# A change to a kernel

A Trainium2 kernel in raw Bass for eight cores. Each change is traced through the code before it is run; then its result is given, and at the end why.

## The inputs

From the reference program:

~~~python
kernel_name = 'mk_prb_d1_jaxref_1024_12a12c'
~~~

The reference program's inputs, by name, type and shape, before any split over the cores:

~~~text
L0_attn_x: float32 [8, 2048, 1024]
L0_attn_Wq: float32 [1024, 1024]
L0_attn_Wk: float32 [1024, 1024]
L0_attn_Wv: float32 [1024, 1024]
L0_attn_Wproj: float32 [1024, 1024]
L0_attn_lq1: float32 [64]
L0_attn_lk1: float32 [64]
L0_attn_lq2: float32 [64]
L0_attn_lk2: float32 [64]
L0_ffn_gate_w: float32 [8, 1024]
L0_ffn_lb_bias: float32 [8]
L0_ffn_expert_gate_w: float32 [8, 512, 1024]
L0_ffn_expert_up_w: float32 [8, 512, 1024]
L0_ffn_expert_down_w: float32 [8, 1024, 512]
L0_ffn_shared_gate_w: float32 [1024, 1024]
L0_ffn_shared_up_w: float32 [1024, 1024]
L0_ffn_shared_down_w: float32 [1024, 1024]
~~~

## The kernel

This version passes the check below. Parts that the changes do not touch are left out, as marked.

~~~python
import math
import numpy as np
import concourse.bass as bass
import concourse.mybir as mybir
from concourse.alu_op_type import AluOpType as AL
from concourse.bass_utils import run_bass_kernel_spmd
F32 = mybir.dt.float32
BF16 = mybir.dt.bfloat16
I32 = mybir.dt.int32
U32 = mybir.dt.uint32
AF = mybir.ActivationFunctionType
AX = mybir.AxisListType.X
C = 1024
T = 2048
NT = 16
HD = 64
E = 8
NQ = 56
NTILE = 39
# ... lines 20 to 23 left out
SB_LO = 16512
SB_HI = 229368
class Lane:
    def __init__(self, sem):
        self.sem = sem
        self.n = 0
# ... lines 30 to 35 stand in the diff
                continue
# ... lines 37 to 42 stand in the diff
        if not sig:
            self.q.append(fn)
# ... lines 45 to 53 stand in the diff
class Ring:
    def __init__(self, nc, name, depth):
        self.sems = [nc.alloc_semaphore(f"{name}{i}") for i in range(depth)]
        self.cnt = [0] * depth
        self.i = 0
    def _slot(self, lane):
        k = self.i % len(self.sems)
        self.i += 1
        if self.cnt[k]:
            lane.need([(self.sems[k], 16 * self.cnt[k])])
        self.cnt[k] += 1
        return self.sems[k], 16 * self.cnt[k]
    def go(self, lane, out, in_, *toks, **kw):
        lane.need(toks)
        sem, v = self._slot(lane)
        lane.q.append(lambda e: e.dma_start(out, in_, **kw).then_inc(sem, 16))
        return sem, v
    def fn(self, lane, f, *toks):
        lane.need(toks)
        sem, v = self._slot(lane)
        lane.q.append(lambda e: f(e).then_inc(sem, 16))
        return sem, v
    def all(self):
        return [(s, 16 * n) for s, n in zip(self.sems, self.cnt) if n]
class Space:
    def __init__(self, nc, name, lo, hi):
        self.nc, self.name, self.at, self.hi = nc, name, lo, hi
    def take(self, name, shape, dt=F32):
        n = int(np.prod(shape[1:])) * (2 if dt == BF16 else 4)
        t = self.nc.alloc_sbuf_tensor_at(f"{name}", list(shape), dt, offset=self.at).ap()
        self.at += (n + 31) // 32 * 32
        assert self.at <= self.hi, (self.name, name, self.at, self.hi)
        return t
def fl(ap):
    return int(np.prod([s for s in ap.shape[1:]]))
def vw(ap, off, dims, parts=128, p0=0):
    f = fl(ap)
    return bass.AP(ap.tensor, p0 * f + off, [[f, parts]] + dims)
def build_program():
    nc = bass.Bass("TRN2", target_bir_lowering=False)
    def din(name, shape):
        return nc.dram_tensor(name, shape, F32, kind="ExternalInput").ap()
    def dint(name, shape, dt):
        return nc.dram_tensor(name, shape, dt, kind="Internal").ap()
    xloc = din("xloc", [T, C])
    xrem = din("xrem", [NQ, 128, 2048])
    wqkv = din("wqkv", [6, 4, 128, 1024])
# ... lines 101 to 107 left out
    cosd = din("cosd", [128, 16 * HD])
    sind = din("sind", [128, 16 * HD])
# ... lines 110 to 118 left out
    PE = Lane(nc.alloc_semaphore("sPE"))
    V = Lane(nc.alloc_semaphore("sV"))
    S = Lane(nc.alloc_semaphore("sS"))
    G = Lane(nc.alloc_semaphore("sG"))
    SP = Lane(None)
    rings = []
    def ring(name, depth):
        rr = Ring(nc, name, depth)
        rings.append(rr)
        return rr
    psum = nc.alloc_psum_tensor("psum", [128, 8, 512], F32).ap()
    bk = [psum[:, i, :] for i in range(8)]
    psb = psum.bitcast(BF16)
    def bank16(i):
        return psb[:, i, :].rearrange("p (a b) -> p a b", b=128)
    def fence():
        toks = [x.tok for x in (PE, V, S, G)]
        for rr in rings:
            toks += rr.all()
        return toks
    def mm(o, lhsT, rhs, start, stop, *toks, sig=False, skip=False):
        return PE.do(lambda e: e.matmul(o, lhsT, rhs, start=start, stop=stop,
                                        skip_group_check=skip), *toks, sig=sig)
# ... lines 142 to 144 left out
    def tt(lane, o, a, b, op, *toks):
        return lane.do(lambda e: e.tensor_tensor(o, a, b, op), *toks)
    def ts(lane, o, a, s1, s2, op0, op1, *toks):
        if op1 is None:
            return lane.do(lambda e: e.tensor_scalar(o, a, s1, None, op0), *toks)
        return lane.do(lambda e: e.tensor_scalar(o, a, s1, s2, op0, op1), *toks)
    def stt(lane, o, a, s, b, op0, op1, *toks):
        return lane.do(lambda e: e.scalar_tensor_tensor(o, a, s, b, op0, op1), *toks)
    def vcp(o, a, *toks):
        return V.do(lambda e: e.tensor_copy(o, a), *toks)
    def gcp(o, a, *toks):
        return G.do(lambda e: e.tensor_copy(o, a), *toks)
    def scp(o, a, *toks):
        return S.do(lambda e: e.copy(o, a), *toks)
    def act(o, a, func, *toks, **kw):
        return S.do(lambda e: e.activation(o, a, func, **kw), *toks)
    def vsum(o, a, *toks):
        return V.do(lambda e: e.reduce_sum(o, a, axis=AX), *toks)
    def vmax(o, a, *toks):
        return V.do(lambda e: e.tensor_reduce(o, a, AX, AL.max), *toks)
    P = Space(nc, "P", SB_LO, SB_LO + 7 * 1024)
    idb = P.take("idb", [128, 128], BF16)
    ub = P.take("ub", [128, 128], BF16)
    mskb = P.take("mskb", [128, 128], BF16)
    onesb = P.take("onesb", [128, 128], BF16)
    ones32 = P.take("ones32", [128, 128])
    gst = P.take("gst", [128, 8, 17], BF16)
    gw32 = P.take("gw32", [128, 8, 8])
    cpool = P.take("cpool", [128, 4])
    lamneg = P.take("lamneg", [128, 1])
    cs8 = P.take("cs8", [128, 8])
    lb8 = P.take("lb8", [128, 8])
    r8 = P.take("r8", [128, 8])
    wm = P.take("wm", [128, 8])
# ... lines 179 to 185 stand in the diff
    for k, val in enumerate(CONST):
        nc.const_aps.register(F32, val, cpool[:, k:k + 1])
    lo1 = SB_LO + 7 * 1024
    B = Space(nc, "B", lo1, SB_HI)
    wld = [B.take(f"wld{i}", [128, 1024]) for i in range(3)]
    st10 = B.take("st10", [128, 112, 10])
    lo2 = B.at
    xnT = B.take("xnT", [128, 2, 8, T], BF16)
    lo3 = B.at
    wldR = ring("wl", 3)
    wld_free = [None] * 3
    wld_i = [0]
    def wload(src, *toks):
        k = wld_i[0] % 3
        wld_i[0] += 1
# ... lines 201 to 208 stand in the diff
        wld_free[k] = (a, b)
        return a, b
    A = Space(nc, "A1", lo3, SB_HI)
    xr = [A.take(f"xr{i}", [128, C]) for i in range(3)]
# ... lines 213 to 220 stand in the diff
    sqb = A.take("sqb", [128, 512])
    t1b = A.take("t1b", [128, 512])
    t2b = A.take("t2b", [128, 512])
    qrow = [A.take(f"qrow{i}", [128, 2, 512], BF16) for i in range(4)]
    stag = [A.take(f"stag{i}", [128, 4, 2, 256], BF16) for i in range(2)]
# ... lines 226 to 230 left out
    wmn = A.take("wmn", [128, 8])
# ... lines 232 to 236 left out
    cR = ring("c", 6)
    ldx = cR.go(SP, gw32.rearrange("p a b -> p (a b)"), gwd[:, :])
    ldl = cR.go(SP, lb8[:, :], lbd[:, :])
    ldq = cR.go(SP, lq4, lqkd[:, :])
    g0 = G.do(lambda e: e.iota(io_f, [[1, 128]], channel_multiplier=0,
                               allow_small_or_imprecise_dtypes=True))
    g1 = G.do(lambda e: e.iota(io_p, [[0, 128]], channel_multiplier=1,
                               allow_small_or_imprecise_dtypes=True))
    g2 = G.do(lambda e: e.iota(r8[:, :], [[1, 8]], channel_multiplier=0,
                               allow_small_or_imprecise_dtypes=True))
    for k, val in enumerate(CONST):
        V.do(lambda e, k=k, val=val: e.memset(cpool[:, k:k + 1], val))
    V.do(lambda e: e.memset(onesb[:, :], 1.0))
    V.do(lambda e: e.memset(ones32[:, :], 1.0))
    t_id = tt(V, idb[:, :], io_f, io_p, AL.is_equal, g0, g1)
    tt(V, ub[:, :], io_p, io_f, AL.is_lt)
    tk = tt(V, mskb[:, :], io_p, io_f, AL.is_gt)
    ts(V, mskb[:, :], mskb[:, :], -30000.0, None, AL.mult, None, tk)
    ts(V, r8[:, :], r8[:, :], -1.0, 8.0, AL.mult, AL.add, g2)
    tg = vcp(gst[:, :, 0:8], gw32[:, :, :], ldx)
# ... lines 257 to 265 stand in the diff
    xrow_free = [None] * 2
    xT_tok = [None] * NT
    lnT_free = [None, None]
    gl_tok = [None, None]
    ld_x = {}
    def ln_load(t):
# ... lines 272 to 277 stand in the diff
                                                b[:, i * 512:i * 512 + 512]), ld_x[t])
# ... lines 279 to 287 stand in the diff
    def ln_b(t):
        k = t % 2
        hi, lo = ln_hl[t]
        dst = xsR.go(SP, XN[t * 128:t * 128 + 128, :],
                     xrow[k].rearrange("p a b -> p (a b)"), hi, lo)
        for hl in range(2):
            for cci in range(8):
                tk = trp(bank16(3 + hl)[:, cci, :], xrow[k][:, hl, cci * 128:cci * 128 + 128],
                         hi, lo, t_id, lnT_free[hl], sig=cci == 7)
            o = xnT[:, hl, :, t * 128:t * 128 + 128]
            lnT_free[hl] = scp(o, bank16(3 + hl), tk)
        xrow_free[k] = (tk, dst)
        xT_tok[t] = tuple(lnT_free)
    def gate_mm(t):
        n = 0
        gb = bk[7 - t % 2]
        for cci in range(8):
            for hl, g in ((0, 0), (0, 8), (1, 0)):
                tk = mm(gb[:, 0:8], xnT[:, hl, cci, t * 128:t * 128 + 128],
                        gst[:, cci, g:g + 8], n == 0, n == 23, *xT_tok[t], t_set,
                        gl_tok[t % 2], sig=n == 23)
                n += 1
        gl_tok[t % 2] = vcp(lgl[:, t, :], gb[:, 0:8], tk)
    def setup_b():
        tk = tt(V, lsc[:, 0:64], lq4[:, 0:64], lq4[:, 64:128], AL.mult, ldq)
        tk = tt(V, lsc[:, 64:128], lq4[:, 128:192], lq4[:, 192:256], AL.mult)
        tk = vsum(ri8[:, 0, 0:2], lsc.rearrange("p (a b) -> p a b", a=2), tk)
        tk = act(ri8[:, 0, 2:4], ri8[:, 0, 0:2], AF.Exp, tk)
        tk = tt(V, ri8[:, 0, 4:5], ri8[:, 0, 2:3], ri8[:, 0, 3:4], AL.subtract, tk)
        tk = ts(V, lamneg[:, :], ri8[:, 0, 4:5], -1.0, -LAMBDA_INIT, AL.mult, AL.add, tk)
        t_s2 = tk
        for cci in range(8):
            tk = mm(bk[6][:, 0:17], onesb[:, :], gst[:, cci, :], cci == 0, cci == 7,
# ... lines 321 to 345 stand in the diff
        a = vcp(st10[:, 2 * n:2 * n + 2, 0:8], b2[:, :, 0:8], tk)
        vcp(st10[:, 2 * n:2 * n + 2, 8:10], b2[:, :, 16:18])
        rq[n, "st"] = tt(V, st10[:, 2 * n:2 * n + 2, 0:8], st10[:, 2 * n:2 * n + 2, 0:8],
                         b2[:, :, 8:16], AL.add, a)
    rq_at = [0]
    def rq_step():
        n = rq_at[0]
        if n < NQ:
# ... lines 354 to 373 stand in the diff
    vR = ring("v", 2)
    qR = ring("q", 2)
    vrow_free = [None] * 2
    qrow_free = [None] * 4
    stag_free = [None] * 2
# ... lines 379 to 382 left out
    def qkv_mm(s):
        ch, t = divmod(s, 16)
        o = bk[s % 3]
        n = 0
        for cci in range(8):
            for hl, wl in ((0, 0), (0, 1), (1, 0)):
                tk = mm(o, xnT[:, hl, cci, t * 128:t * 128 + 128], wb[ch % 2][:, wl, cci, :],
                        n == 0, n == 23, *(ev.get(s - 3) or ()), *wb_tok[ch, cci // 2], *xT_tok[t], sig=n == 23)
                n += 1
        if t == 15:
            wb_free[ch % 2] = tk
        return tk
    def v_post(s, pe):
        ch, t = divmod(s, 16)
        k = s % 2
        o4 = bk[s % 3].rearrange("p (a b) -> p a b", b=128)
        hi = scp(vrow[k][:, :, 1, :], o4, pe, vrow_free[k])
        lo = tt(V, vrow[k][:, :, 0, :], o4, vrow[k][:, :, 1, :], AL.subtract, hi, vrow_free[k])
        ev[s] = (hi, lo)
        later.append((s + 1, lambda: v_store(s, k, hi, lo)))
    def v_store(s, k, hi, lo):
        ch, t = divmod(s, 16)
        vrow_free[k] = vR.go(SP, VD[t, :, ch * 4:ch * 4 + 4, :, :], vrow[k][:, :, :, :], hi, lo)
    def qk_post(s, pe):
        ch, t = divmod(s, 16)
# ... lines 408 to 419 left out
        x1 = tt(V, t18, o8, cb, AL.mult, pe, small.get("t1"), *cs_lds)
        tt(V, t28[:, :, 0:32], o8[:, :, 32:64], vw(sins, t * 64, [[0, 8], [1, 32]]), AL.mult)
        x2 = tt(V, t28[:, :, 32:64], o8[:, :, 0:32], vw(sins, t * 64 + 32, [[0, 8], [1, 32]]),
                AL.mult)
        ev[s] = (sq, x2)
        x3 = tt(V, t1b[:, :], t1b[:, :], t2b[:, :], AL.add, x1, x2)
        x3 = tt(V, t18, t18, vw(ri8, k2 * 8, [[1, 8], [0, 64]]), AL.mult, x3, a)
        hi = scp(qrow[k3][:, 0, :], t1b[:, :], x3, qrow_free[k3])
        lo = tt(V, qrow[k3][:, 1, :], t1b[:, :], qrow[k3][:, 0, :], AL.subtract, hi)
        small["t1"] = lo
        later.append((s + 3, lambda: qk_tr(s, k3, hi, lo)))
    def qk_tr(s, k3, hi, lo):
        ch, t = divmod(s, 16)
        kb = s % 2
        tb = bank16(3 + kb)
        for h in range(4):
            for hl in range(2):
                tk = trp(tb[:, h * 2 + hl, :], qrow[k3][:, hl, h * 128:h * 128 + 128], hi, lo,
                         trb_free[kb], sig=h == 3 and hl == 1)
        qrow_free[k3] = tk
        pr = (s // 2) % 2
        c0 = (t % 2) * 128
        trb_free[kb] = scp(stag[pr][:, :, :, c0:c0 + 128].rearrange("p a b c -> p (a b) c"), tb,
                           tk, stag_free[pr])
        if t % 2 == 1:
            dd = QD if ch >= 4 else KD
            h0 = (ch % 2) * 4
            dst = bass.AP(dd.tensor, h0 * 2 * 128 * T + (t - 1) * 128,
# ... lines 448 to 455 stand in the diff
    gu_free = [[], [], []]
    ahead = []
    def wq(src, fin):
        if len(ahead) == 3:
            wpop(2)
        ahead.append((fin, *wload(src)))
    def wpop(keep=0):
        while len(ahead) > keep:
            fin, k, tk = ahead.pop(0)
            fin(k, tk)
    def gu_quant(j, g):
        def fin(k, tk):
# ... lines 468 to 485 stand in the diff
        if ch == 0 and t + 4 < NT:
            ln_load(t + 4)
        if ch + 1 < 6 and t % 4 == 0:
            wnext = wload(wqkv[ch + 1, t // 4])
# ... lines 490 to 497 stand in the diff
            gu_free[0] = gu_free[1] = [*x_free, *vrow_free]
        if s in (84, 86, 88, 90):
# ... lines 500 to 512 stand in the diff
        later[:] = [f for f in later if f[0] > s]
        for _, f in now:
            f()
        if ch < 2:
# ... lines 517 to 523 stand in the diff
    dnw = A2.take("dnw", [128, 2, 8, C], BF16)
    sil = [A2.take(f"sil{i}", [128, 512]) for i in range(2)]
    hh = [A2.take(f"hh{i}", [128, 512]) for i in range(2)]
    A2 = Space(nc, "A2t", SB_HI - 8 * 1024 - 24, SB_HI)
    xsb = [A2.take(f"xsb{i}", [128, 512]) for i in range(3)]
    zer = A2.take("zer", [128, 512], BF16)
    RT = Space(nc, "RT", at_rt, at_rt + 32 * 1024)
# ... lines 531 to 544 left out
    io40 = RT.take("rio40", [128, 40])
    til = RT.take("rtil", [128, 8])
    endt = RT.take("rend", [128, 9])
    big = RT.take("rbig", [128, 40, 8])
    e40 = RT.take("re40", [128, 40])
    m40 = RT.take("rm40", [128, 40])
    n40 = RT.take("rn40", [128, 40])
    rt_done = []
# ... lines 553 to 556 left out
    def routing():
        for lane in (G, V, S):
# ... lines 559 to 611 left out
        for _ in range(8):
# ... lines 613 to 621 left out
        vcp(pre.rearrange("p a b -> p (a b)"), bk[7][:, 128:256], pk)
        tk_ = vcp(tot.rearrange("p a b -> p (a b)"), bk[7][:, 256:384], pk)
        d = V.do(lambda e: e.memset(tp[:, 0, :], 0.0))
        for i in range(16):
            d = tt(V, tp[:, i + 1, :], tp[:, i, :], tot[:, i, :], AL.add, d, tk_)
            if i % 6 == 5:
                yield
        for o, k in ((O1, 0), (O2, 1)):
            a = tt(V, L[:, 0:16, :], o[:, 0:16, :], bc_t(wm, 16), AL.mult, wk, rt_done[-1] if k else None)
            rt_done.append(vsum(c12[:, k, :], L[:, 0:16, :], a))
        yield
        a = tt(V, T1[:, 0:16, :].rearrange("p a b -> p (a b)").rearrange("p (a b) -> p a b", b=16),
               vw(tp, 128, [[1, 8], [0, 16]]), vw(io16, 0, [[0, 8], [1, 16]]), AL.is_gt, d, g0)
        a = vsum(til[:, :], T1[:, 0:16, :].rearrange("p a b -> p (a b)").rearrange(
            "p (a b) -> p a b", b=16), a)
        d = V.do(lambda e: e.memset(endt[:, 0:1], 0.0))
        for i in range(8):
            d = tt(V, endt[:, i + 1:i + 2], endt[:, i:i + 1], til[:, i:i + 1], AL.add, d, a)
        yield
        a = ts(V, til[:, :], endt[:, 0:8], 128.0, None, AL.mult, None, d)
        x = tt(V, pre[:, :, :], pre[:, :, :], tp[:, 0:16, :], AL.add)
        x = tt(V, pre[:, :, :], pre[:, :, :], bc_t(til, 16), AL.add, x, a)
        for o, k in ((O1, 0), (O2, 1)):
            a = tt(V, T1[:, 0:16, :], o[:, 0:16, :], pre[:, :, :], AL.mult, x, V.tok)
            a = vsum(q4[:, k * 16:k * 16 + 16], T1[:, 0:16, :], a)
            rt_done.append(vcp(slot[:, k, :], q4[:, k * 16:k * 16 + 16], a))
        yield
        a = tt(V, big[:, :, :], vw(endt, 1, [[0, 40], [1, 8]]), vw(io40, 0, [[1, 40], [0, 8]]),
               AL.is_le, d, gi)
        a = vsum(e40[:, :], big[:, :, :], a)
# ... lines 652 to 665 stand in the diff
    dn_tok = {}
    dn_i = [0]
    def dn_quant():
        i = dn_i[0]
        dn_i[0] += 1
        def fin(k, tk):
            dn_tok[i] = wsplit(k, tk, dnw[:, 0, i, :], dnw[:, 1, i, :], *rt_done)
        wq(wsdn[i], fin)
    zR = ring("z", 2)
    z_i = [0]
    def zero():
        j = z_i[0]
        if j < NTILE:
            z_i[0] += 1
            zR.go(SP, XG[j * 128:j * 128 + 128, :].rearrange("p (a b) -> p a b", b=512),
                  vw(zer, 0, [[0, 4], [1, 512]]), tz[0])
    hT_tok = {}
    gu_last = [None]
    hT_free = [rq[NQ - 1, "pe"]]
# ... lines 685 to 688 left out
    gu_free[2] = [y for x in xrow_free for y in x]
    def gu_step(hf, ic, bl, n):
        j = hf * 8 + ic
        k = n % 2
        c0 = hf * 1024 + bl * 512
# ... lines 694 to 708 left out
        sl = slice(bl * 512, bl * 512 + 512)
        hi = scp(hT[:, ic, 0, sl], hh[k][:, :], b, *hT_free)
        lo = tt(V, hT[:, ic, 1, sl], hh[k][:, :], hT[:, ic, 0, sl], AL.subtract, hi)
# ... lines 712 to 719 left out
    def dn_load(n):
        hf, r = divmod(n, 16)
        co, tl = divmod(r, 8)
# ... lines 723 to 727 left out
        toks = [x for ic in range(8) for bl in range(2) for x in hT_tok[hf, ic, bl]]
# ... lines 729 to 747 left out
    for i in range(2):
        gub.append(nc.alloc_sbuf_tensor_at(f"gub{i}", [128, 8, 2, 1024], BF16,
                                           offset=M0 + i * 48 * 1024).ap())
        dnb.append(nc.alloc_sbuf_tensor_at(f"dnb{i}", [128, 4, 2, 1024], BF16,
                                           offset=M0 + i * 48 * 1024 + 32 * 1024).ap())
# ... lines 753 to 761 left out
    for b, A in enumerate((H0, A3)):
# ... lines 763 to 775 left out
    def head_load(h):
# ... lines 777 to 779 left out
        def go(o, src, *toks):
            return lambda: hd_tok[h].append(hdR.go(SP, o, src, *(hd_free[b] or ()), *toks))
# ... lines 782 to 808 left out
    for hf in range(2):
# ... lines 810 to 849 left out
        for r in range(16):
            co, tl = divmod(r, 8)
            pend = later[:]
            later.clear()
            dn_step(hf, co, tl, hf * 16 + r)
# ... lines 855 to 872 left out
        later.clear()
    while z_i[0] < NTILE:
        zero()
    pe_dn = PE.tok
# ... lines 877 to 884 stand in the diff
    wx_i = [6]
    def expert_piece():
        x, i = divmod(wx_i[0], 6)
        k = wx_i[0] % 2
        wx_i[0] += 1
        if x < E:
            ld = wxR.go(G, wx[:, k, :].rearrange("p (a b) -> p a b", b=1024),
                        bass.AP(wexp.tensor, (x * 12 + 2 * i) * 128 * 1024,
                                [[1024, 128], [128 * 1024, 2], [1, 1024]]), wx_free[k])
            wx_tok.append((x, i, k, ld))
        if len(wx_tok) > 1 or x == E:
            expert_split()
    wx_tok = []
# ... lines 898 to 905 stand in the diff
        b = tt(G, to[:, :, 1, :], src, to[:, :, 0, :], AL.subtract, a)
        wx_free[k] = b
        if i in (3, 5):
            sem = (rd_gu if i == 3 else rd_dn)[x]
            G.need([b])
            G.q.append(lambda e: e.sem_inc(sem, 1))
    A = A3
# ... lines 913 to 921 left out
    A = Space(nc, "A3t", SB_HI - 8 * 1024 - 24, SB_HI)
    xsc = [A.take(f"xsc{i}", [128, 2048], BF16) for i in range(2)]
    f3 = fence()
    G.need(x0_tok)
    G.q.append(lambda e: e.sem_inc(rd_gu[0], 1))
    G.q.append(lambda e: e.sem_inc(rd_dn[0], 1))
    SP.need([pe_dn])
    head_clear(1, pe_dn)
    hd_free[1] = [pe_dn]
    scR = ring("sc", 2)
    sgR = ring("sg", 4)
# ... lines 933 to 938 left out
    def scatter(t):
        k = t % 2
        ld = sc_ld[t]
# ... lines 942 to 961 left out
    def a_s(i):
# ... lines 963 to 965 left out
        c0 = 0 if len(parts) == 2 else parts[0][2]
        for c in range(2):
            for pi, (kt, q0, col, n) in enumerate(parts):
                o = psum[:, b0 + c, col:col + n]
                ks = slice(kt * 128, kt * 128 + 128)
                qsl = slice(qb * 512 + q0, qb * 512 + q0 + n)
                dg = kt >= 4 * qb
                end = c == 1 and pi == len(parts) - 1
# ... lines 974 to 984 left out
    def a_p(i):
        k = i % 3
        parts = items[i][3]
        c0 = 0 if len(parts) == 2 else parts[0][2]
# ... lines 989 to 992 left out
        lo = tt(V, pl[k][:, :, c0:512], p32[k][:, :, c0:512], ph[k][:, :, c0:512], AL.subtract,
                h0, h1)
        p_tok[i] = (h1, lo)
    def a_av(i):
# ... lines 997 to 1001 left out
        for kt, q0, col, n in parts:
            for sub in range(q0 // 128, 4):
                for c in range(2):
# ... lines 1005 to 1008 left out
                    sl = slice(s0, s0 + 128)
                    st = x == 0 and a % 3 == 0
                    end = kt == 4 * qb + sub if sub in (0, 3) else kt == 4 * qb + 1
# ... lines 1012 to 1024 left out
    ep = {}
    def epilogue(i, h, qb, pe):
# ... lines 1027 to 1033 left out
        c0 = scp(ac[:, 0:3, 0:129], av3(4, 3), early, *fr)
# ... lines 1035 to 1038 left out
    def ep_a(i, h, qb, n, k, cs):
        ac, oo = acs[k], oob[k]
        f = 8 * 130
        s0, s1 = vw(ac, 128, [[260, 4]]), vw(ac, 258, [[260, 4]])
# ... lines 1043 to 1067 left out
    def ep_c2(i, h, qb, n, k, r_, hi):
        oo = oob[k]
        for j in range(4):
            sl = slice(j * 128, j * 128 + 128)
            lo = stt(V, obf[k][:, 1, sl], oo[:, j, :], ars[k][:, j:j + 1], obf[k][:, 0, sl],
# ... lines 1073 to 1078 left out
        for hl in range(2):
# ... lines 1080 to 1092 left out
    yb = [C1.take(f"yb{i}", [128, C]) for i in range(2)]
# ... lines 1094 to 1097 left out
    hTm = [C1.take(f"hTm{i}", [128, 2, 4, 128], BF16) for i in range(2)]
    wpb = C1.take("wpb", [128, 8, 2, C], BF16)
    wpl = [C1.take(f"wpl{i}", [128, C]) for i in range(2)]
    oT = [C1.take("oT0", [128, 8, 2, 256], BF16)]
    xgR = ring("xg", 2)
    yR = ring("y", 2)
    gm, dm = {}, {}
    xg_ld = {}
    xgr_free = [None] * 2
    xg_tok = {}
    xt_free = [None, None]
# ... lines 1109 to 1111 left out
    def xg_tr(j):
        k = j % 2
        for hl in range(2):
            for cci in range(8):
                tk = trp(bank16(4 + hl)[:, cci, :], xgr[k][:, hl, cci * 128:cci * 128 + 128],
                         xg_ld[j], xt_free[hl], sig=cci == 7)
            if hl == 0:
                xt_free[0] = scp(xgT[k][:, 0, :, :], bank16(4), tk, gm.get(j - 2))
            else:
                xt_free[1] = vcp(xgT[k][:, 1, :, :], bank16(5), tk, gm.get(j - 2))
        xgr_free[k] = tk
        xg_tok[j] = tuple(xt_free)
    def xg_first():
        m = max(x[0] for x in ep if x[1] == "cp")
        for hl in range(2):
# ... lines 1127 to 1130 left out
        xgr_free[0] = tk
# ... lines 1132 to 1137 left out
    SP.need(f3)
    for i in range(NI):
# ... lines 1140 to 1151 left out
        for _, f in now:
# ... lines 1153 to 1156 left out
            scatter(i // 12)
        if i == NI - 24:
            SP.need(sgR.all())
            xg_load(0)
            xg_load(1)
# ... lines 1162 to 1188 stand in the diff
    def m_gu(j):
# ... lines 1190 to 1195 stand in the diff
            for cci in range(8):
                for hl, wl in ((0, 0), (0, 1), (1, 0)):
                    for g in range(2):
                        x = e.matmul(bk[g], xgT[k][:, hl, cci, :],
                                     gub[p][:, cci, wl, g * 512:g * 512 + 512],
                                     start=cci == 0 and hl == 0 and wl == 0,
# ... lines 1202 to 1210 stand in the diff
        a = act(msl[:, :], bk[0], AF.Silu, tk, mo.get("ms"))
        b = tt(V, mh[:, :], msl[:, :], bk[1], AL.mult, a, tk, mo.get("mh"))
        gt_free[0], gt_free[1] = a, b
        mo["ms"] = b
        hi = scp(hro[k][:, 0, :], mh[:, :], b, mo.get((j - 2, "ht")))
        lo = tt(V, hro[k][:, 1, :], mh[:, :], hro[k][:, 0, :], AL.subtract, hi)
        mo["mh"] = lo
        mo[j, "hl"] = (hi, lo)
# ... lines 1219 to 1237 stand in the diff
            for ic in range(4):
                for hl, wl in ((0, 0), (0, 1), (1, 0)):
                    for co in range(2):
                        x = e.matmul(bk[2 + co], hTm[k][:, hl, ic, :],
                                     dnb[p][:, ic, wl, co * 512:co * 512 + 512],
                                     start=ic == 0 and hl == 0 and wl == 0,
# ... lines 1244 to 1258 stand in the diff
        later.pop(0)[1]()
    od_all = odR.all()
    f4 = fence()
    G.need(f4)
    while wx_i[0] <= 6 * E:
        expert_piece()
    wpR = ring("wp", 2)
    wpl_free = [None, None]
    wp_all = []
    oTR = ring("ot", 2)
    oT_tok = {}
    oT_free = [None, None]
    def o_load(t):
        kk = (t // 2) % 2
        oT_tok[t // 2] = oTR.go(SP, oT[kk].rearrange("p a b c -> p (a b) c"), bass.AP(
# ... lines 1274 to 1281 stand in the diff
        if j == NTILE - 6:
# ... lines 1283 to 1321 stand in the diff
        for i in range(2):
            tks.append(gyR.fn(G, lambda e, i=i: e.indirect_dma_start(
                out=gy[k][i][:, :], out_offset=None, in_=YD[:, :],
                in_offset=bass.IndirectOffsetOnAxis(ap=slot[:, i, t:t + 1], axis=0)), gy_free[k]))
        gy_tok[t] = tks
    def f_mm(t):
        kk = (t // 2) % 2
        k = t % 2
        c0 = (t % 2) * 128
        tks = []
        for co in range(2):
# ... lines 1333 to 1339 stand in the diff
            tks.append(tk)
        oT_free[kk] = tk
        a = stt(V, fx[k][:, :], gy[k][0][:, :], c12[:, 0, t:t + 1], fx[k][:, :], AL.mult, AL.add,
                *gy_tok[t], fx_tok[t])
        a = stt(V, fx[k][:, :], gy[k][1][:, :], c12[:, 1, t:t + 1], fx[k][:, :], AL.mult, AL.add, a)
# ... lines 1345 to 1351 stand in the diff
        fx_free[t % 2] = ouR.go(SP, out[t * 128:t * 128 + 128, :], fx[t % 2][:, :], b)
    f_load(0)
    f_load(1)
    for t in range(NT):
# ... lines 1356 to 1359 left out
        if t + 2 < NT:
            f_load(t + 2)
    for rr in rings:
        SP.need(rr.all())
    with nc.Block("main") as blk:
        blk.tensor(PE.run)
        blk.vector(V.run)
        blk.scalar(S.run)
        blk.gpsimd(G.run)
        blk.sync(SP.run)
    return nc
_CACHE = {}
def _tile(a):
    return a.reshape(-1, 128, a.shape[1])
def _prep_inputs(inputs):
# ... lines 1375 to 1377 left out
    ch = []
    for name in ("Wv", "Wk", "Wq"):
        wt = f[f"L0_attn_{name}"].T
        for co in range(2):
# ... lines 1382 to 1431 left out
~~~

## The check

Each version is built for the chip and then run in the instruction-level simulator with its race detector on. The run must end, and the outputs must be finite and agree with the reference within bounds. A version can fail by a data race, a semaphore race, a deadlock, NaN or inf, wrong values, a read of memory that it has not written, or a refusal by the build. The simulator fills memory that was never written with NaN and refuses most reads of bytes that still belong to an earlier tile.

## Change 1, to the kernel above

~~~diff
--- before.py
+++ after.py
@@ -30,6 +30,8 @@
         self.q = []
         self.seen = {}
         self.tok = None
+        self.waits = set()
+        self.incs = set()
     def need(self, toks):
         for tk in toks:
             if tk is None:
@@ -37,6 +39,7 @@
             h, v = tk
             if self.seen.get(id(h), 0) < v:
                 self.seen[id(h)] = v
+                self.waits.add(len(self.q))
                 self.q.append(lambda e, h=h, v=v: e.wait_ge(h, v))
     def do(self, fn, *toks, sig=True):
         self.need(toks)
@@ -45,9 +48,33 @@
             return None
         self.n += 1
         sem = self.sem
+        self.incs.add(len(self.q))
         self.q.append(lambda e: fn(e).then_inc(sem, 1))
         self.tok = (sem, self.n)
         return self.tok
+    def unless(self, reg, val, q0, n0):
+        part = list(enumerate(self.q))[q0:]
+        self.q = self.q[:q0]
+        waits, incs = self.waits, self.incs
+        n1 = self.n
+        def f(e):
+            with e.If_eq(reg(), val):
+                n = n0
+                for i, fn in part:
+                    if i in waits:
+                        fn(e)
+                    if i in incs:
+                        if n:
+                            e.wait_ge(self.sem, n)
+                        e.sem_inc(self.sem, 1)
+                        n += 1
+                assert n == n1
+            with e.Else():
+                for _, fn in part:
+                    fn(e)
+        self.q.append(f)
+        self.waits = {i for i in waits if i < q0}
+        self.incs = {i for i in incs if i < q0}
     def run(self, e):
         for fn in self.q:
             fn(e)
@@ -179,7 +206,6 @@
     lgl = P.take("lgl", [128, 16, 8])
     c12 = P.take("c12", [128, 2, 16])
     slot = P.take("slot", [128, 2, 16], U32)
-    tabE = P.take("tabE", [128, 40], I32)
     tabN = P.take("tabN", [128, 40], I32)
     tab2 = P.take("tab2", [128, 40], I32)
     CONST = [LN_EPS, RMS_EPS, 64.0 * RMS_EPS, LOG_OML]
@@ -201,8 +227,12 @@
         tk = wldR.go(SP, wld[k][:, :], src, *(wld_free[k] or ()), *toks)
         return k, tk
     def wsplit(k, tk, hi, lo, *toks):
-        a = scp(hi, wld[k].rearrange("p (a b) -> p a b", b=hi.shape[-1])
-                if len(hi.shape) == 3 else wld[k][:, :], tk, *toks)
+        a = wsplit_hi(k, tk, hi, *toks)
+        return wsplit_lo(k, tk, hi, lo, a, *toks)
+    def wsplit_hi(k, tk, hi, *toks):
+        return scp(hi, wld[k].rearrange("p (a b) -> p a b", b=hi.shape[-1])
+                   if len(hi.shape) == 3 else wld[k][:, :], tk, *toks)
+    def wsplit_lo(k, tk, hi, lo, a, *toks):
         src = (wld[k].rearrange("p (a b) -> p a b", b=hi.shape[-1])
                if len(hi.shape) == 3 else wld[k][:, :])
         b = tt(V, lo, src, hi, AL.subtract, a, tk, *toks)
@@ -213,8 +243,8 @@
     vrow = [A.take(f"vrow{i}", [128, 4, 2, 128], BF16) for i in range(2)]
     at_xrow = A.at
     xrow = [A.take(f"xrow{i}", [128, 2, C], BF16) for i in range(2)]
-    xqb = [A.take(f"xqb{i}", [128, 8, 256], BF16) for i in range(4)]
-    xqs = [A.take(f"xqs{i}", [128, 8, 256], BF16) for i in range(4)]
+    xqb = [A.take(f"xqb{i}", [128, 8, 256], BF16) for i in range(5)]
+    xqs = [A.take(f"xqs{i}", [128, 8, 256], BF16) for i in range(3)]
     wb = [A.take(f"wb{i}", [128, 2, 8, 512], BF16) for i in range(2)]
     coss = A.take("coss", [128, 16, HD])
     sins = A.take("sins", [128, 16, HD])
@@ -257,9 +287,11 @@
     tt(V, gst[:, :, 8:16], gw32[:, :, :], gst[:, :, 0:8], AL.subtract, tg)
     V.do(lambda e: e.memset(gst[:, :, 16:17], 1.0))
     t_set = V.tok
-    cR.go(SP, coss.rearrange("p a b -> p (a b)"), cosd[:, :])
-    cs_ld = cR.go(SP, sins.rearrange("p a b -> p (a b)"), sind[:, :])
-    cs_lds = cR.all()
+    cs_lds = []
+    def cs_load():
+        cR.go(SP, coss.rearrange("p a b -> p (a b)"), cosd[:, :])
+        cR.go(SP, sins.rearrange("p a b -> p (a b)"), sind[:, :])
+        cs_lds.extend(cR.all())
     xrR = ring("xr", 3)
     xsR = ring("xs", 2)
     x_free = [None] * 3
@@ -272,6 +304,11 @@
         ld_x[t] = xrR.go(SP, xr[t % 3][:, :], xloc[t * 128:t * 128 + 128, :], x_free[t % 3])
     ln_hl = {}
     def ln_a(t):
+        ln_a1(t)
+        ln_a2(t)
+        ln_a3(t)
+    ln_sc = {}
+    def ln_a1(t):
         b, k = xr[t % 3], t % 2
         for i in range(2):
             tk = V.do(lambda e, i=i: e.bn_stats(lnst[:, k, i * 6:i * 6 + 6],
@@ -279,9 +316,15 @@
         tk = V.do(lambda e: e.bn_aggr(lnmv[:, k, :], lnst[:, k, :]), tk)
         s1 = act(lnr[:, k, 0:1], lnmv[:, k, 1:2], AF.Ln, tk, t_set, bias=LN_EPS)
         s1 = act(lnr[:, k, 0:1], lnr[:, k, 0:1], AF.Exp, s1, scale=-0.5)
+        ln_sc[t] = (s1, tk)
+    def ln_a2(t):
+        b, k = xr[t % 3], t % 2
         xn = ts(V, b[:, :], b[:, :], lnmv[:, k, 0:1], lnr[:, k, 0:1],
-                AL.subtract, AL.mult, s1, tk)
-        hi = scp(xrow[k][:, 0, :], b[:, :], xn, *(xrow_free[k] or ()))
+                AL.subtract, AL.mult, *ln_sc[t])
+        ln_hl[t] = scp(xrow[k][:, 0, :], b[:, :], xn, *(xrow_free[k] or ()))
+    def ln_a3(t):
+        b, k = xr[t % 3], t % 2
+        hi = ln_hl[t]
         lo = tt(V, xrow[k][:, 1, :], b[:, :], xrow[k][:, 0, :], AL.subtract, hi)
         x_free[t % 3] = lo
         ln_hl[t] = (hi, lo)
@@ -321,25 +364,26 @@
                     t_s2, gl_tok[1], sig=cci == 7)
         tk = vcp(ri8[:, 1, :], bk[6][:, 0:8], tk)
         gl_tok[1] = tt(V, cs8[:, :], ri8[:, 1, :], bk[6][:, 8:16], AL.add, tk)
-    xqR = ring("xq", 4)
+    xqR = ring("xq", 5)
     rq = {}
     def rq_load(n):
-        rq[n, "ld"] = xqR.go(G, xqb[n % 4].rearrange("p a b -> p (a b)"), xrem[n],
-                             rq.get((n - 4, "pe")), rq.get((n - 4, "cv")))
+        first = xT_tok[11] if n == 0 else ()
+        rq[n, "ld"] = xqR.go(G, xqb[n % 5].rearrange("p a b -> p (a b)"), xrem[n],
+                             rq.get((n - 5, "pe")), rq.get((n - 5, "cv")), *first)
     def rq_conv(n):
-        rq[n, "cv"] = act(xqs[n % 4][:, :, :], xqb[n % 4][:, :, :], AF.Square, rq[n, "ld"],
-                          rq.get((n - 4, "pe")))
+        rq[n, "cv"] = act(xqs[n % 3][:, :, :], xqb[n % 5][:, :, :], AF.Square, rq[n, "ld"],
+                          rq.get((n - 3, "pe")))
     def rq_mm(n):
-        k = n % 4
+        kb, ks = n % 5, n % 3
         bb = bk[5 + n % 2]
         for i in range(2):
             for cci in range(8):
-                mm(bb[:, i * 32:i * 32 + 17], xqb[k][:, cci, i * 128:i * 128 + 128],
+                mm(bb[:, i * 32:i * 32 + 17], xqb[kb][:, cci, i * 128:i * 128 + 128],
                    gst[:, cci, :], cci == 0, cci == 7, rq[n, "ld"], rq[n, "cv"], rq.get((n - 2, "st")),
                    *gl_tok)
             for cci in range(8):
                 tk = mm(bb[:, i * 32 + 17:i * 32 + 18],
-                        xqs[k][:, cci, i * 128:i * 128 + 128], onesb[:, 0:1],
+                        xqs[ks][:, cci, i * 128:i * 128 + 128], onesb[:, 0:1],
                         cci == 0, cci == 7, sig=cci == 7)
         rq[n, "pe"] = tk
         b2 = bb[:, 0:64].rearrange("p (a b) -> p a b", b=32)
@@ -354,20 +398,22 @@
             rq_load(n)
         if 0 <= n - 2 < NQ:
             rq_conv(n - 2)
-        if 0 <= n - 3 < NQ:
-            rq_mm(n - 3)
+        if 0 <= n - 4 < NQ:
+            rq_mm(n - 4)
         rq_at[0] += 1
     wb_tok = {}
     wb_free = [None, None]
     def w_quant(ch, i):
         w_split(ch, i, *wload(wqkv[ch, i]))
+    def w_center(k, tk):
+        x3 = wld[k].rearrange("p (a b) -> p a b", b=128)
+        a = vsum(wmn[:, :], x3, tk, V.tok)
+        a = ts(V, wmn[:, :], wmn[:, :], -1.0 / 128.0, None, AL.mult, None, a)
+        return tt(V, x3, x3, vw(wmn, 0, [[1, 8], [0, 128]]), AL.add, a)
     def w_split(ch, i, k, tk):
         o = wb[ch % 2]
         if ch < 2:
-            x3 = wld[k].rearrange("p (a b) -> p a b", b=128)
-            a = vsum(wmn[:, :], x3, tk, V.tok)
-            a = ts(V, wmn[:, :], wmn[:, :], -1.0 / 128.0, None, AL.mult, None, a)
-            tk = tt(V, x3, x3, vw(wmn, 0, [[1, 8], [0, 128]]), AL.add, a)
+            tk = w_center(k, tk)
         wb_tok[ch, i] = wsplit(k, tk, o[:, 0, 2 * i:2 * i + 2, :], o[:, 1, 2 * i:2 * i + 2, :],
                                wb_free[ch % 2])
     ev = {}
@@ -448,8 +494,6 @@
                           [[T, 128], [128 * T, 8], [1, 256]])
             tok = trb_free[kb]
             stag_free[pr] = qR.go(SP, dst, stag[pr].rearrange("p a b c -> p (a b) c"), tok)
-    ln_load(0)
-    ln_load(1)
     A2 = Space(nc, "A2", lo3, SB_HI)
     guw = [A2.take(f"guw{i}", [128, 2, 2, 8, 128], BF16) for i in range(3)]
     gu_tok = {}
@@ -468,18 +512,41 @@
             b = guw[j % 3]
             gu_tok[j, g] = wsplit(k, tk, b[:, 0, g, :, :], b[:, 1, g, :, :], *gu_free[j % 3])
         wq(wsgu[j % 8, g], fin)
-    wq0 = [wload(wqkv[0, i]) for i in range(2)]
+    w0, c0 = {}, {}
+    def w0_hi(i):
+        w0[i, "hi"] = wsplit_hi(w0[i][0], c0[i], wb[0][:, 0, 2 * i:2 * i + 2, :])
+    def w0_lo(i):
+        wb_tok[0, i] = wsplit_lo(w0[i][0], c0[i], wb[0][:, 0, 2 * i:2 * i + 2, :],
+                                 wb[0][:, 1, 2 * i:2 * i + 2, :], w0[i, "hi"])
+    ln_load(0)
+    w0[0] = wload(wqkv[0, 0])
+    w0[1] = wload(wqkv[0, 1])
+    ln_load(1)
+    w0[2] = wload(wqkv[0, 2])
     ln_load(2)
-    ln_a(0)
+    ln_a1(0)
+    c0[0] = w_center(*w0[0])
+    ln_a2(0)
+    w0_hi(0)
+    c0[1] = w_center(*w0[1])
+    w0_hi(1)
+    ln_a3(0)
     ln_b(0)
-    w_split(0, 0, *wq0[0])
-    w_split(0, 1, *wq0[1])
-    w_quant(0, 2)
-    ln_a(1)
-    ln_b(1)
+    w0_lo(0)
+    w0[3] = wload(wqkv[0, 3])
+    w0_lo(1)
+    c0[2] = w_center(*w0[2])
+    ln_a1(1)
+    w0_hi(2)
+    ln_a2(1)
+    w0_lo(2)
     ln_load(3)
-    w_quant(0, 3)
+    c0[3] = w_center(*w0[3])
+    ln_a3(1)
+    w0_hi(3)
+    w0_lo(3)
     ln_a(2)
+    gate_mm(0)
     due = 0.0
     for s in range(96):
         ch, t = divmod(s, 16)
@@ -490,8 +557,8 @@
         if ch + 1 < 6 and t % 4 == 2:
             w_split(ch + 1, t // 4, *wnext)
         if s >= 16:
-            due += 59.0 / 78.0
-            while due >= 1.0 and rq_at[0] < NQ + 3:
+            due += 60.0 / 78.0
+            while due >= 1.0 and rq_at[0] < NQ + 4:
                 due -= 1.0
                 rq_step()
         if s == 84:
@@ -500,13 +567,18 @@
             gu_quant((s - 84) // 4, (s - 84) // 2 % 2)
         if s in (86, 88, 90, 92):
             wpop()
-        if ch == 0 and t + 3 < NT:
+        if ch == 0 and 3 < t + 3 < NT:
             ln_a(t + 3)
         pe = qkv_mm(s)
         if ch == 0:
+            if t == 0:
+                ln_b(1)
+                ln_a(3)
+                cs_load()
+            else:
+                gate_mm(t)
             if t + 2 < NT:
                 ln_b(t + 2)
-            gate_mm(t)
         if s == 4:
             setup_b()
         now = [f for f in later if f[0] <= s]
@@ -517,7 +589,7 @@
             v_post(s, pe)
         else:
             qk_post(s, pe)
-    while rq_at[0] < NQ + 3:
+    while rq_at[0] < NQ + 4:
         rq_step()
     hT = A2.take("hT", [128, 8, 2, 1024], BF16)
     at_rt = A2.at
@@ -652,14 +724,16 @@
         a = ts(V, e40[:, :], e40[:, :], 7.0, None, AL.min, None, a)
         x = V.do(lambda e: e.memset(n40[:, :], 1.0))
         x = tt(V, n40[:, 1:40], e40[:, 1:40], e40[:, 0:39], AL.not_equal, a, x)
-        rt_done.append(vcp(tabE[:, :], e40[:, :], a))
+        x = ts(V, n40[:, :], n40[:, :], -8.0, 8.0, AL.mult, AL.add, x)
+        x = tt(V, n40[:, :], n40[:, :], e40[:, :], AL.max, x)
         rt_done.append(vcp(tabN[:, :], n40[:, :], x))
         yield
-        x = a
-        a = vcp(m40[:, :], e40[:, :], x)
+        a = vcp(m40[:, :], e40[:, :], a)
         for st in range(2, 8, 2):
             y = ts(V, n40[:, :], e40[:, :], float(st), -2.0, AL.is_ge, AL.mult, V.tok)
             a = tt(V, m40[:, :], m40[:, :], n40[:, :], AL.add, a, y)
+        y = ts(V, n40[:, :], io40[:, :], endt[:, 8:9], 2.0, AL.is_ge, AL.mult, V.tok, a)
+        a = tt(V, m40[:, :], m40[:, :], n40[:, :], AL.max, a, y)
         rt_done.append(vcp(tab2[:, :], m40[:, :], a))
         yield
     rt = routing()
@@ -877,8 +951,8 @@
     z_tok = zR.all()
     rd_gu = [nc.alloc_semaphore(f"lg{i}") for i in range(E)]
     rd_dn = [nc.alloc_semaphore(f"ln{i}") for i in range(E)]
-    end_gu = [nc.alloc_semaphore(f"eg{i}") for i in range(E)]
-    end_dn = [nc.alloc_semaphore(f"en{i}") for i in range(E)]
+    end_gu = nc.alloc_semaphore("egu")
+    end_dn = nc.alloc_semaphore("edn")
     wx = nc.alloc_sbuf_tensor_at("wx", [128, 2, 2048], F32, offset=M0 + 96 * 1024).ap()
     wxR = ring("wx", 2)
     wx_free = [None, None]
@@ -898,8 +972,8 @@
     def expert_split():
         x, i, k, ld = wx_tok.pop(0)
         if i in (0, 4) and x >= 2:
-            end = (end_gu if i == 0 else end_dn)[x - 2]
-            G.q.append(lambda e: e.wait_ge(end, 1))
+            end = end_gu if i == 0 else end_dn
+            G.q.append(lambda e: e.wait_ge(end, 2 ** (x - 1)))
         to = gub[x % 2][:, 2 * i:2 * i + 2] if i < 4 else dnb[x % 2][:, 2 * i - 8:2 * i - 6]
         src = wx[:, k, :].rearrange("p (a b) -> p a b", b=1024)
         a = gcp(to[:, :, 0, :], src, ld)
@@ -1162,27 +1236,43 @@
         if i == NI - 8:
             xg_first()
     assert not hjobs
+    regs = []
+    for lane, m in ((PE, 6), (V, 1), (S, 1)):
+        rl = []
+        regs.append(rl)
+        lane.q.append(lambda e, rl=rl, m=m: rl.extend(e.alloc_register(f"rg{i}") for i in range(m)))
+    r_pe, r_v, r_s = regs
+    def pe_regs(j):
+        PE.q.append(lambda e: e.reg_load(r_pe[2 * (j % 3)], tabN[0:1, j:j + 1]))
+        PE.q.append(lambda e: e.reg_load(r_pe[2 * (j % 3) + 1], tab2[0:1, j:j + 1]))
     def pe_expert(j, end, ld):
+        def leaf(e, lo, hi):
+            if hi - lo == 1:
+                e.sem_inc(end, 2 ** lo)
+                e.wait_ge(ld[lo], 1)
+                return
+            mid = (lo + hi) // 2
+            with e.If_lt(r_pe[2 * (j % 3)], mid):
+                leaf(e, lo, mid)
+            with e.Else():
+                leaf(e, mid, hi)
         def f(e):
-            e.reg_load(reg[0], tabN[0:1, j:j + 1])
-            e.reg_load(reg[1], tabE[0:1, j:j + 1])
-            with e.If_eq(reg[0], 1):
-                for x in range(E):
-                    with e.If_eq(reg[1], x):
-                        for y in range(x):
-                            e.sem_inc(end[y], 1)
-                        e.wait_ge(ld[x], 1)
+            with e.If_lt(r_pe[2 * (j % 3)], E):
+                leaf(e, 0, E)
         PE.q.append(f)
-    reg = []
-    PE.q.append(lambda e: reg.extend(e.alloc_register(f"rg{i}") for i in range(3)))
     def pe_either(j, body):
         def f(e):
-            e.reg_load(reg[2], tab2[0:1, j:j + 1])
-            with e.If_eq(reg[2], 1):
+            with e.If_eq(r_pe[2 * (j % 3) + 1], 1):
                 body(e, 1)
             with e.Else():
                 body(e, 0)
+        PE.n += 1
+        PE.incs.add(len(PE.q))
         PE.q.append(f)
+    MAYBE = 2 * T // 128
+    def pe_unless(j, q0, n0):
+        if j >= MAYBE:
+            PE.unless(lambda: r_pe[2 * (j % 3) + 1], 2, q0, n0)
     gt_free = [ex_tok[NI - 1], ex_tok[NI - 2]]
     xt_free[:] = [acc_free[0], acc_free[1]]
     mo = {"htf": acc_free[2]}
@@ -1190,6 +1280,7 @@
         k = j % 2
         PE.need([gm.get(j - 1)])
         pe_expert(j, end_gu, rd_gu)
+        q0, n0 = len(PE.q), PE.n
         PE.need([*xg_tok[j], *gt_free])
         sem = PE.sem
         def body(e, p):
@@ -1202,9 +1293,9 @@
                                      stop=cci == 7 and hl == 1)
             x.then_inc(sem, 1)
         pe_either(j, body)
-        PE.n += 1
         tk = PE.tok = (sem, PE.n)
         gm[j] = tk
+        pe_unless(j, q0, n0)
     def m_post(j):
         k = j % 2
         tk = gm[j]
@@ -1219,19 +1310,24 @@
     def m_ht(j):
         k = j % 2
         tb = bank16(6)
+        q0, n0 = len(PE.q), PE.n
         for hl in range(2):
             for ic in range(4):
                 tk = trp(tb[:, hl * 4 + ic, :], hro[k][:, hl, ic * 128:ic * 128 + 128],
                          *mo[j, "hl"], mo.get("htf"), sig=hl == 1 and ic == 3)
+        pe_unless(j, q0, n0)
         mo[j, "ht"] = tk
-        mo["htf"] = mo[j, "hc"] = scp(hTm[k].rearrange("p a b c -> p (a b c)"), psb[:, 6, :], tk,
-                                      dm.get(j - 2))
+    def m_hc(j):
+        k = j % 2
+        mo["htf"] = mo[j, "hc"] = scp(hTm[k].rearrange("p a b c -> p (a b c)"), psb[:, 6, :],
+                                      mo[j, "ht"], dm.get(j - 2))
     db2 = [ex_tok[NI - 1], ex_tok[NI - 2]]
     yb_free = [None, None]
     def m_dn(j):
         k = j % 2
         PE.need([dm.get(j - 1)])
         pe_expert(j, end_dn, rd_dn)
+        q0, n0 = len(PE.q), PE.n
         PE.need([mo[j, "hc"], *db2])
         sem = PE.sem
         def body(e, p):
@@ -1244,15 +1340,31 @@
                                      stop=ic == 3 and hl == 1)
             x.then_inc(sem, 1)
         pe_either(j, body)
-        PE.n += 1
         tk = PE.tok = (sem, PE.n)
         dm[j] = tk
-        a = scp(yb[k][:, 0:512], bk[2], tk, yb_free[k])
-        b = vcp(yb[k][:, 512:1024], bk[3], tk, yb_free[k])
+        pe_unless(j, q0, n0)
+    def m_y(j):
+        k = j % 2
+        a = scp(yb[k][:, 0:512], bk[2], dm[j], yb_free[k])
+        b = vcp(yb[k][:, 512:1024], bk[3], dm[j], yb_free[k])
         db2[0], db2[1] = a, b
         mo[j, "y"] = (a, b)
+    def maybe(j, f):
+        if j < MAYBE:
+            f(j)
+            return
+        at = []
+        for lane, r in ((S, r_s), (V, r_v)):
+            lane.q.append(lambda e, r=r: e.reg_load(r[0], tab2[0:1, j:j + 1]))
+            at.append((lane, r, len(lane.q), lane.n))
+        f(j)
+        for lane, r, q0, n0 in at:
+            if len(lane.q) > q0:
+                lane.unless(lambda r=r: r[0], 2, q0, n0)
     def y_store(j):
         yb_free[j % 2] = yR.go(SP, YD[j * 128:j * 128 + 128, :], yb[j % 2][:, :], *mo[j, "y"])
+    pe_regs(0)
+    xg_tr(1)
     m_gu(0)
     while later:
         later.sort(key=lambda z: z[0])
@@ -1274,8 +1386,12 @@
             OD.tensor, t * 128, [[T, 128], [128 * T, 16], [1, 256]]), oT_free[kk])
     for j in range(NTILE):
         if j:
+            if j + 1 < NTILE:
+                xg_tr(j + 1)
+            m_ht(j - 1)
             m_gu(j)
-        m_post(j)
+            maybe(j - 1, m_hc)
+        maybe(j, m_post)
         if j == 2:
             for lane in (V, S, SP):
                 lane.need(f4)
@@ -1283,39 +1399,44 @@
             SP.need(od_all)
             o_load(0)
         if j + 1 < NTILE:
-            xg_tr(j + 1)
-        if j >= 1:
-            m_dn(j - 1)
-        m_ht(j)
+            pe_regs(j + 1)
         if j + 2 < NTILE:
             xg_load(j + 2)
         if j >= 1:
+            m_dn(j - 1)
+            maybe(j - 1, m_y)
             y_store(j - 1)
+        if j == NTILE - 2:
+            oT.append(nc.alloc_sbuf_tensor_at("oT1", [128, 8, 2, 256], BF16, offset=lo1).ap())
+            SP.need(xgr_free)
+            o_load(2)
         if 8 <= j < 16:
             i = j - 8
             ld = wpR.go(SP, wpl[i % 2][:, :], wprj[i], wpl_free[i % 2])
             a = scp(wpb[:, i, 0, :], wpl[i % 2][:, :], ld)
             wp_all.append(tt(V, wpb[:, i, 1, :], wpl[i % 2][:, :], wpb[:, i, 0, :], AL.subtract, a))
             wpl_free[i % 2] = wp_all[-1]
+    m_ht(NTILE - 1)
+    maybe(NTILE - 1, m_hc)
     m_dn(NTILE - 1)
+    maybe(NTILE - 1, m_y)
     y_store(NTILE - 1)
     A = Space(nc, "A5", M0, M0 + 96 * 1024)
-    oT.append(A.take("oT1", [128, 8, 2, 256], BF16))
     gy = [[A.take(f"gy{i}{k}", [128, C]) for k in range(2)] for i in range(2)]
     fx = [A.take(f"fx{i}", [128, C]) for i in range(2)]
-    f5 = fence()
-    for lane in (V, S, SP, G):
-        lane.need(f5)
+    SP.need([PE.tok])
+    G.need([PE.tok, *yR.all()])
     gyR = ring("gy", 4)
     fxR = ring("fx", 2)
     ouR = ring("ou", 2)
     gy_tok, fx_tok = {}, {}
     gy_free = [None, None]
     fx_free = [None, None]
-    pb_free = [*gt_free, *db2]
+    pb_free = [mo["htf"], ep[31, "cp"], *xt_free]
+    p_bank = [6, 7, 4, 5]
     def f_load(t):
         k = t % 2
-        if t % 2 == 0 and t:
+        if t % 2 == 0 and t >= 4:
             o_load(t)
         fx_tok[t] = fxR.go(SP, fx[k][:, :], SH[t * 128:t * 128 + 128, :], fx_free[k])
         tks = []
@@ -1333,7 +1454,7 @@
             m = 0
             for h in range(8):
                 for hl, wl in ((0, 0), (0, 1), (1, 0)):
-                    tk = mm(bk[2 * k + co], oT[kk][:, h, hl, c0:c0 + 128],
+                    tk = mm(bk[p_bank[2 * k + co]], oT[kk][:, h, hl, c0:c0 + 128],
                             wpb[:, h, wl, co * 512:co * 512 + 512], m == 0, m == 23,
                             oT_tok[t // 2], pb_free[2 * k + co], *wp_all, sig=m == 23)
                     m += 1
@@ -1345,7 +1466,7 @@
         gy_free[k] = a
         for co in range(2):
             sl = slice(co * 512, co * 512 + 512)
-            pb_free[2 * k + co] = b = tt(V, fx[k][:, sl], fx[k][:, sl], bk[2 * k + co], AL.add, a,
+            pb_free[2 * k + co] = b = tt(V, fx[k][:, sl], fx[k][:, sl], bk[p_bank[2 * k + co]], AL.add, a,
                                          tks[co])
         later.append(lambda: f_store(t, b))
     def f_store(t, b):
~~~

### Trace

1. The hunks, in order.
 - `Lane`: `waits`, `incs` and a new `unless`.
 - `tabE` goes; `wsplit` becomes `wsplit_hi` and `wsplit_lo`.
 - `xqb` 4→5, `xqs` 4→3.
 - `cs_load` is deferred; `ln_a` is cut into three.
 - `rq_*` use moduli 5 and 3, with the matmul one step later.
 - A new preamble; `gate_mm` and `ln_b` are reordered.
 - `tabN` holds an expert or 8; `tab2` holds parity or 2.
 - `end_gu` and `end_dn` become one semaphore each, with powers of two.
 - Registers on PE, V and S; skipping through `pe_unless` and `maybe`.
 - The expert loop is reordered; `oT1` moves to `lo1`, and its load to j = 37.
 - Fence `f5` is replaced by narrow waits; `p_bank = [6, 7, 4, 5]`.

2. `unless`: does the skip branch keep the counts? For `m_gu`, `q0, n0` are taken after `pe_expert`. `pe_either` does `PE.n += 1` and `PE.incs.add(len(PE.q))` before the append. The skip branch runs every index in `waits`, then `e.wait_ge(self.sem, n)` and `e.sem_inc(self.sem, 1)`, and ends at n0+1 = n1. `seen` stays true because both branches execute the waits. The sequencer's increment cannot overtake earlier engine increments, because the lane waits for its own count first. Indices at or above q0 are dropped from both sets, so no stale index survives.

3. Register lifetime. Set j%3 is used by `m_gu(j)` in trip j, and by `m_ht(j)` and `m_dn(j)` in trip j+1. `pe_regs(j+2)` is queued in trip j+1 before `m_dn(j)` and writes another set; `pe_regs(j+3)` comes in trip j+2. At j = 32 the set is 2, the loads of trip 33 touch set 1 (j = 34), and no overlap arises. S and V reload their single register before each conditional. The tables are written by V in routing, and the attention phase has since put PE and S behind later V tokens.

4. Table values. `n40` is 1 at a change, so `n40*-8+8` is 0 there and 8 elsewhere; the max with `e40` gives the expert or 8. Column 0 keeps the memset 1, so tile 0 always enters. `m40` is e40 mod 2; `io40 >= endt[8]` times 2 raises padding tiles to 2. `n40` is overwritten only behind `V.tok`. The scalar `endt[:, 8:9]` is fp32 [P,1], legal beside an immediate. The 4096 assignments need at least 32 tiles, so `MAYBE` = 32 never skips a needed check.

5. One semaphore for eight experts: can G's wait pass early? Entering x adds 2^x. Experts 0..x-2 add at most 2^(x-1)-1, below the threshold 2^(x-1); entering x-1 or above meets it. The increment follows `PE.need([gm.get(j-1)])`, so expert x-2's matmuls have completed. All increments come from PE in order. For x = 7 the threshold is 64. With expert x-1 of one tile and expert x-2 with tokens, G's down pieces for x-1 need end_dn ≥ 2^(x-2), which `m_dn(j-2)` at the latest gave before `m_gu(j)`. No cycle appears where experts x-2 and x-1 both have tokens.

6. Preamble. `ln_load(3)` needs `x_free[0]`, set in `ln_a3(0)`, printed earlier. `w0[3]` takes slot 0, and `w0_lo(0)` is just before it. At s = 0 `wload` takes slot 1, freed by `w0_lo(1)`. `wmn` is shared, but each `w_center` starts behind `V.tok`. At s = 0 `ln_b(1)` sets `xrow_free[1]` before `ln_a(3)` writes `xrow[1]`; `ln_b(2)` then precedes `ln_a(4)` at s = 1. At s = 12 `ln_a(15)` is last. `lnmv` and `lnr` slot 0 are reused by tile 2 only behind `bn_aggr`, queued on V after tile 0's `ts`, whose wait included `s1`. `qkv_mm(0)` finds four `wb_tok[0, i]` entries.

7. `cs_lds` starts empty: does a reader see it empty? `qk_post` begins at s = 32, and `cs_load` extends it at s = 0. Closed.

8. The `rq` ring. Step n loads n and needs pe(n-5), recorded at step n-1; conv n-2 needs pe(n-5), recorded too. Step 0 uses `xT_tok[11]`, set by s = 9, while the first step comes at s = 17. 60 steps fit in 80·60/78 = 61, and a tail loop follows. The bytes of 5+3 tiles equal 4+4, so `hT` (32 KiB) still lies over them and waits on pe(55).

9. Expert loop, trips 0, 1, 33, 38. Before it `xg_tr(1)` uses banks 4 and 5 behind `acc_free[0]`, `acc_free[1]`. Trip 1: `xg_tr(2)` writes `xgT[0]` behind gm(0); `m_ht(0)` has `mo[0,"hl"]` from trip 0; `m_hc(0)` precedes `m_dn(0)`. Trip 33: `hro[1]` waits on (31,"ht"), set in trip 32; `hTm[0]` for tile 32 waits on dm(30). In trip 38 no `xg_tr` or load follows, and the tail runs ht, hc, dn, y for 38. Skipped tiles store an old but written `yb` into `YD` rows above the used ones, which no slot gathers.

10. Is `xgT[1]` now written under pending epilogue steps? Its placement is in left-out lines. `xgT[0]`, from the same list, is already written at NI-8 while attention still runs, which fits a separate place.

11. `oT1` at `lo1`: 8·2·256·2 = 8 KiB. What lay there is set by left-out lines. The wait `SP.need(xgr_free)` fits `xgr`: at j = 37 `xg_tr(38)` has been queued, the last load was `xg_load(38)` at j = 36, so both tokens are final. `o_load(2)` picks kk = 1; `f_load` starts new loads at t = 4, after `f_mm(1)` sets `oT_free[0]`.

12. The lost `f5`. `gy` and `fx` take 24 KiB from M0, inside `gub0`. Its matmul readers on PE are covered by `PE.tok`. Its last writer is G for expert 6; G increments `rd_gu[6]` behind its own token and PE waits on it on entry, so SP is ordered through PE, provided expert 6 has tokens. `YD` is covered by `yR.all()` on G. SP's earlier `f3` and `f4` waits cover `SH`.

13. Banks at the end. Bank 6 waits on the last `mo["htf"]`, bank 7 on `ep[31,"cp"]` (8 heads by 4 blocks, last index 31; the key form appears in `xg_first`), banks 4 and 5 on `xt_free` of tile 38. Banks 2 and 3 may still be evacuated, in other banks. The Trainium skill's PSUM page asks for guarding by bank, which these tokens do.

14. Weighing. No step followed a suspicion to a failure. The riskiest new access is the `fx` and `gy` DMAs over `gub0` without the full fence; `SP.need([PE.tok])` with `rd_gu` closes it for `fx`, and `G.need([PE.tok, *yR.all()])` for `gy`. Residual doubt lies in the hidden placements of steps 10 and 11 and in control flow on V and S. A pass is the forecast.

Verdict before the run: it passes the check (chance of passing: 80 in 100).

### Result

The version passed the check. It also gave the right result on a Trainium2 chip.

## Why change 1 passed

A near version deadlocked:

~~~text
DeadlockException: Deadlock detected!
simulate(): machine quiescent with 5 timeline(s) still parked — deadlock:
  Core 0: ACT waits for DVE, DVE waits for ACT.
  The program has branches, so an instruction said to be still to come may never run.
  Core 0: ACT is stuck at I-39062 (EventSemaphore, just after kernel.py:1351): sV (Sem101) is 2209 and must be >= 2210. DVE I-34828 (EventSemaphore) would add 2, but comes 5 instructions after I-34823, where DVE is stuck; 81 more instructions would add to it.
[cut]
~~~

From that version to this one:

~~~diff
--- before.py
+++ after.py
@@ -32,4 +32,5 @@
         self.tok = None
         self.waits = set()
+        self.incs = set()
     def need(self, toks):
         for tk in toks:
@@ -48,4 +49,5 @@
         self.n += 1
         sem = self.sem
+        self.incs.add(len(self.q))
         self.q.append(lambda e: fn(e).then_inc(sem, 1))
         self.tok = (sem, self.n)
@@ -54,19 +56,24 @@
         part = list(enumerate(self.q))[q0:]
         self.q = self.q[:q0]
-        kept = [fn for i, fn in part if i in self.waits]
-        self.waits = {i for i in self.waits if i < q0}
+        waits, incs = self.waits, self.incs
         n1 = self.n
         def f(e):
             with e.If_eq(reg(), val):
-                for fn in kept:
-                    fn(e)
-                if n1 > n0:
-                    if n0:
-                        e.wait_ge(self.sem, n0)
-                    e.sem_inc(self.sem, n1 - n0)
+                n = n0
+                for i, fn in part:
+                    if i in waits:
+                        fn(e)
+                    if i in incs:
+                        if n:
+                            e.wait_ge(self.sem, n)
+                        e.sem_inc(self.sem, 1)
+                        n += 1
+                assert n == n1
             with e.Else():
                 for _, fn in part:
                     fn(e)
         self.q.append(f)
+        self.waits = {i for i in waits if i < q0}
+        self.incs = {i for i in incs if i < q0}
     def run(self, e):
         for fn in self.q:
@@ -1260,4 +1267,6 @@
             with e.Else():
                 body(e, 0)
+        PE.n += 1
+        PE.incs.add(len(PE.q))
         PE.q.append(f)
     MAYBE = 2 * T // 128
@@ -1285,5 +1294,4 @@
             x.then_inc(sem, 1)
         pe_either(j, body)
-        PE.n += 1
         tk = PE.tok = (sem, PE.n)
         gm[j] = tk
@@ -1333,5 +1341,4 @@
             x.then_inc(sem, 1)
         pe_either(j, body)
-        PE.n += 1
         tk = PE.tok = (sem, PE.n)
         dm[j] = tk
~~~

The easiest place to break is `maybe(j, m_post)`, where ACT and DVE alternate inside one skipped part. `act(msl...)` yields `a`; DVE's multiply waits for `a` and yields `b`; ACT's `hro` copy waits for `b` and yields `hi`; DVE's subtract waits for `hi`.

The new skip branch walks `for i, fn in part:` and, at each index, runs the wait if it is in `waits` and does `e.sem_inc(self.sem, 1)` if it is in `incs`. ACT therefore signals `a` before it waits for `b`, as in the branch that computes.

The near version ran all of `kept` first and only then `e.sem_inc(self.sem, n1 - n0)`. ACT would withhold `a` while waiting for `b`; DVE would withhold `b` while waiting for `a`. The message fits: ACT needs sV 2210 at 2209, and the DVE instruction that "would add 2" lies beyond DVE's own stuck wait. Two is DVE's count in `m_post`. The message does not name the call, but of the parts under `maybe` only `m_post` gives DVE two increments and makes ACT wait on sV.

The deciding rule comes from the code and the message: where two engines signal each other back and forth inside a skipped part that keeps its waits, each increment must stay ahead of the waits that depend on it.

The trace in hindsight. The forecast was right, but the decisive risk was not tested. Step 2's "runs every index in `waits`, then `e.wait_ge(self.sem, n)`" holds for `m_gu`, whose one increment follows all its waits, but it is false as a description of `unless`: the loop interleaves waits and increments by index, and the order quoted is in essence the near version's. Step 2 also tested only `m_gu` on PE, with one increment; the ACT and DVE exchange in `m_post`, two increments on each lane, went untraced.

Recounts of the other steps hold: 61 due steps for 60, thresholds up to 64, 24 KiB at M0, register set 2 for tile 32. Steps 10 and 11 rested on left-out placements, and step 13 inferred that 31, the index printed in the diff, is the last one of `ep`; the pass settles these for the input that was run. Nothing printed shows whether the run covers the case that step 12 sets aside, an expert 6 without tokens.

To carry over. When a change skips a stretch of work on several engines but keeps its semaphore counts, check that each engine's skip path keeps every increment in its original place among the waits, especially where two engines signal each other back and forth inside the stretch.
